# A change to a kernel

A Trainium2 kernel in raw Bass. Each change is traced through the code before it is run; then its result is given, and at the end why.

## The inputs

The reference program's inputs, by name, type and shape:

~~~text
L0_attn_a_hidden_states: float32 [4, 512, 128]
L0_attn_a_Wq: float32 [128, 128]
L0_attn_a_Wk: float32 [128, 128]
L0_attn_a_Wv: float32 [128, 128]
L0_attn_a_Wo: float32 [128, 128]
L0_attn_a_norm_w: float32 [16]
L0_attn_b_W_Q: float32 [128, 128]
L0_attn_b_W_K: float32 [128, 128]
L0_attn_b_W_V: float32 [128, 128]
L0_ffn_Wqkv: float32 [6, 128, 3072]
L0_ffn_q_scale: float32 [6, 64]
L0_ffn_k_scale: float32 [6, 64]
L0_ffn_Wo: float32 [6, 1024, 128]
L0_ffn_ln_g: float32 [6, 128]
L0_ffn_ln_b: float32 [6, 128]
L0_ffn_W1: float32 [6, 128, 682]
L0_ffn_b1: float32 [6, 682]
L0_ffn_W2: float32 [6, 341, 128]
L0_ffn_b2: float32 [6, 128]
~~~

## The kernel

This version passes the check below. Parts that the changes do not touch are left out, as marked.

~~~python
LOG = {}
import numpy as np
def build_hybrid(nc, x_in, tabs, wa, wb, wf, out):
    import math
    from contextlib import ExitStack
    import concourse.bass as bass
    from concourse import mybir
    F32, F32R, BF16 = mybir.dt.float32, mybir.dt.float32r, mybir.dt.bfloat16
    ALU, ACT, AX = mybir.AluOpType, mybir.ActivationFunctionType, mybir.AxisListType
    C = 128
    B, N = 4, 512
    TOK = B * N
    DEPTH, HEADS, DH, WIN = 6, 16, 64, 32
    HQ = 4
    QUADS = HEADS // HQ
    TILES = N // 128
    FF = 341
    FFC = [128, 128, FF - 256]
    EPS = 1e-5
    AH, AD = 8, 16
    LN2 = math.log(2.0)
    ctx = ExitStack()
    with ctx:
        def sb(name, shape, dt=F32, scope=ctx):
            return scope.enter_context(nc.sbuf_tensor(name, shape, dt))
        def sem(name, scope=ctx):
            return scope.enter_context(nc.semaphore(name))
        class Signal:
            def __init__(self, name, per=1, count=1, ahead=0):
                self.sem, self.per, self.count, self.ahead = sem(name), per, count, ahead
        class Steps:
            def __init__(self, eng, step, used=((1, 0),)):
                self.eng, self.step = eng, step
                self.known = {} if isinstance(step, int) else {(m, c): eng.snap(step * m + c) for m, c in used}
            def count(self, sig, at=0):
                key = (sig.count * sig.per, (at + 1 + sig.ahead - sig.count) * sig.per)
                if isinstance(self.step, int):
                    assert self.step * key[0] + key[1] > 0
                    return self.step * key[0] + key[1]
                if key not in self.known:
                    LOG.setdefault(str(self.eng.engine), set()).add(key)
                    self.known[key] = self.eng.snap(self.step * key[0] + key[1])
                return self.known[key]
        ps = ctx.enter_context(nc.psum_tensor("ps", [128, 8, 512], F32))
        xT = sb("xT", [C, TOK])
        zT = sb("zT", [C, TOK])
# ... lines 47 to 84 stand in the diff
                        now = Steps(sp, n + 1, ((1, 0), (16, 0), (32, 0)))
                        for j in range(2):
                            sp.dma_start(w_raw[:, j], wf["wqkv"][bass.ds(n * 2 + j, 1)].rearrange("l c n -> (l c) n")).then_inc(raw_in[j].sem, 16)
                        for j in range(2):
                            sp.wait_ge(lo_done[j].sem, now.count(lo_done[j]))
                            for part, w in enumerate((w_hi, w_lo)):
                                sp.dma_start(split_w[bass.ds(n * 2 + j, 1), part].rearrange("l c n -> (l c) n"), w[:, j].bitcast(F32)).then_inc(split_out[j].sem, 16)
# ... lines 92 to 94 left out
                def _(pool):
                    cleared = sem("a_cleared", scope)
                    nc.gpsimd.memset(zero[:, :], 0.0).then_inc(cleared, 1)
                    pool.wait_ge(cleared, 1)
                    with pool.Fori(0, DEPTH * QUADS // 2) as n:
                        now = Steps(pool, n + 1, ((1, 0), (16, 0), (32, 0)))
                        for j in range(2):
                            pool.wait_ge(raw_in[j].sem, now.count(raw_in[j]))
                            pool.wait_ge(split_out[j].sem, now.count(split_out[j], -1))
                            nc.gpsimd.tensor_tensor(w_hi[:, j], w_raw[:, j], zero[:, :].broadcast_to([C, 6 * 128]), ALU.add).then_inc(hi_done[j].sem, 1)
                            pool.wait_ge(hi_done[j].sem, now.count(hi_done[j]))
# ... lines 106 to 232 stand in the diff
        STEPS = DEPTH * B
        NJ = 3
        NO, SS, FB = (3, 4), (5, 6), 7
        def per_quad(name, per=1, ahead=0):
            return Signal(name, per, QUADS, ahead)
        ORDER = ([("qk", 0, i) for i in range(4)] + [("qk", 1, i) for i in range(4)] + [("v", 0, i) for i in range(TILES)]
                 + [("qk", 2, i) for i in range(4)] + [("v", 1, i) for i in range(TILES)] + [("qk", 3, i) for i in range(4)]
# ... lines 240 to 267 left out
        PE_USES = [(1, -1), (1, 0), (1, 2), *((2, c) for c in range(-2, 1)), (3, -5), (3, -4), (3, -3), (3, 0), *((4, c) for c in range(-4, 2)),
                   (64, -64), (64, -32), *((256, 64 * c) for c in range(-4, 1))]
        ACT_USES = [(1, -1), (32, 32), (2, -1), (2, 0), (3, -5), (3, -4), (3, -3), *((4, c) for c in range(-3, 2))]
        POOL_USES = [*((4, c) for c in range(-4, 1)), *((16, c) for c in range(-12, 1, 4))]
        DVE_USES = [(1, -1), (1, 1), (3, -5), (3, -4), (3, -3), *((4, c) for c in range(-4, 2)), *((8, c) for c in range(-6, 1, 2)),
                    *((256, 64 * c) for c in range(-4, 1))]
        def stage_ffn(phase):
            scope = ExitStack()
            with scope:
                def t(name, shape, dt=F32):
                    return sb(f"f{phase}_" + name, shape, dt, scope=scope)
# ... lines 279 to 283 left out
                mask, ones = t("mask", [128, 768], BF16), t("ones", [128, 128])
                identb = t("identb", [128, 128], BF16)
                xs, xh, x1 = t("xs", [C, N]), t("xh", [C, N], F32R), t("x1", [C, N])
                xl = xs[:, :].bitcast(F32R)
                sq, ab, rn, u = t("sq", [128, 4, N]), t("ab", [128, 2, 4, N]), t("rn", [128, 2, N]), t("u", [128, 4, N])
# ... lines 289 to 295 left out
                consts, zeroed = sem(f"f{phase}_consts", scope), sem(f"f{phase}_zeroed", scope)
                masked, xs_first = sem(f"f{phase}_masked", scope), sem(f"f{phase}_xs_first", scope)
                split_first = sem(f"f{phase}_split_first", scope)
# ... lines 299 to 305 left out
                def steps_of(eng, step):
                    step(FIRST, False, True)
                    with eng.Fori(FIRST + 1, FIRST + STEPS) as s:
                        step(s, True, True)
                    step(FIRST + STEPS, True, False)
# ... lines 311 to 337 left out
                    def step(s, prev, cur, new_layer=None):
                        now = Steps(sp, s + 1, SP_USES)
                        if new_layer is not None:
                            sp.wait_ge(qk_read[3].sem, now.count(qk_read[3], -1))
                            load_qkv(new_layer)
                        next_col = N if not prev else sp.snap((s + 1) % B * N)
                        for k in range(QUADS):
                            if k in (1, 2) and cur:
                                i = k - 1
                                for tile in range(TILES):
                                    sp.wait_ge(v_read[tile].sem, now.count(v_read[tile], i))
                                half = slice(512 * i, 512 * i + 512)
                                sp.dma_start(vs[WIN:128, :, half], v[0:128 - WIN, :, half]).then_inc(vs_dma.sem, 16)
                                sp.dma_start(vs[0:WIN, 1:TILES, half], v[128 - WIN:128, 0:TILES - 1, half]).then_inc(vs_dma.sem, 16)
                            if k == 3 and cur:
                                sp.wait_ge(x2.sem, now.count(x2, -3))
                                sp.wait_ge(qk_ready[3].sem, now.count(qk_ready[3], 3))
                                sp.dma_start(xs[0:64, :], zT[0:64, bass.ds(next_col, N)]).then_inc(xs_done.sem, 16)
                                sp.dma_start(xs[64:128, 1:N], zT[64:128, bass.ds(next_col, N - 1)]).then_inc(xs_done.sem, 16)
                            if k == 3 and new_layer is not None:
                                sp.wait_ge(wo_ready.sem, now.count(wo_ready, -1))
                                load_out(new_layer)
                            if cur:
                                sp.wait_ge(s_ready.sem, now.count(s_ready, k - 1))
                                sp.wait_ge(rope_k.sem, now.count(rope_k, k))
                                for h in range(HQ):
                                    rows = slice(32 * h, 32 * h + 32)
                                    sp.dma_start(kb[rows, :, h, PAD:], ab[rows, k % 2, 2:4, :]).then_inc(k_dma.sem, 16)
                            if cur if k else prev:
                                g = k - 1
                                sp.wait_ge(o_ready[1].sem, now.count(o_ready[1], g - 1))
                                sp.wait_ge(p_tr.sem, now.count(p_tr, g))
                                for w in range(4):
                                    rows = slice(32 * w, 32 * w + 32)
                                    sp.dma_start(tb[rows, w, :], pt[rows, :]).then_inc(t_dma.sem, 16)
                        if new_layer is not None:
                            sp.wait_ge(x2.sem, now.count(x2, -1))
                            load_ff(new_layer)
# ... lines 376 to 410 left out
                                nc.tensor.matmul(bank("qk", g, i), wh[:, g, i, :], xh[:, :], start=True, stop=False)
                                nc.tensor.matmul(bank("qk", g, i), wh[:, g, i, :], xl, start=False, stop=False)
                                nc.tensor.matmul(bank("qk", g, i), wl[:, g, i, :], xh[:, :], start=False, stop=True).then_inc(qk_ready[i].sem, 1)
# ... lines 414 to 508 left out
                            nc.tensor.matmul(f, mean_w[:, :], fs[:, :], start=True, stop=True).then_inc(F["mean"].sem, 1)
# ... lines 510 to 513 left out
                            pe.wait_ge(F["sq"].sem, now.count(F["sq"], -1))
                            nc.tensor.matmul(f, mean_w[:, :], fq[:, :], start=True, stop=True).then_inc(F["var"].sem, 1)
# ... lines 516 to 551 left out
                                nc.scalar.activation(sq[:, i, :], bank("qk", g, i), ACT.Square).then_inc(sq_done.sem, 1)
                                nc.scalar.activation(ab[:, g % 2, i, :], bank("qk", g, i), ACT.Identity, scale=pa[:, g, i:i + 1]).then_inc(qk_read[i].sem, 1)
# ... lines 554 to 588 left out
                            act.wait_ge(F["x1"].sem, now.count(F["x1"], -1))
                            nc.scalar.activation(fs[0:64, :], x1[0:64, :], ACT.Copy).then_inc(fs_done.sem, 1)
                            nc.scalar.activation(fs[64:128, 1:N], x1[64:128, 0:N - 1], ACT.Copy).then_inc(fs_done.sem, 1)
                            act.wait_ge(F["xc"].sem, now.count(F["xc"], -1))
                            nc.scalar.activation(fq[:, :], fc[:, :], ACT.Square).then_inc(F["sq"].sem, 1)
# ... lines 594 to 597 left out
                            act.wait_ge(F["var"].sem, now.count(F["var"], -1))
                            nc.scalar.activation(fq[:, :], ps[:, FB, :], ACT.Ln, bias=EPS).then_inc(F["lnv"].sem, 1)
                            act.wait_ge(F["lnv"].sem, now.count(F["lnv"], -1))
                            nc.scalar.activation(fq[:, :], fq[:, :], ACT.Exp, scale=-0.5).then_inc(F["rstd"].sem, 1)
                            act.wait_ge(F["xn"].sem, now.count(F["xn"], -1))
# ... lines 603 to 628 left out
                    def step(s, prev, cur):
                        now = Steps(pool, s + 1, POOL_USES)
                        for k in range(QUADS):
                            if cur:
                                pool.wait_ge(sq_done.sem, now.count(sq_done, 4 * k + 3))
                                nc.gpsimd.tensor_tensor(sq[:, 0:3:2, :], sq[:, 0:3:2, :], sq[:, 1:4:2, :], ALU.add).then_inc(sq_sum.sem, 1)
                                pool.wait_ge(r_done.sem, now.count(r_done, k))
                                pool.wait_ge(gain.sem, now.count(gain, k))
                                nc.gpsimd.tensor_tensor(ab[:, k % 2, 0:2, :], u[:, 0:2, :], rn[:, 0:1, :].broadcast_to([128, 2, N]), ALU.mult).then_inc(rope_q.sem, 1)
                            if cur if k else prev:
                                g = k - 1
                                pool.wait_ge(p_inv.sem, now.count(p_inv, g))
                                prow = p[:, :].rearrange("p (n k) -> p n k", k=64)
                                nc.gpsimd.tensor_tensor(prow, prow, rs[:, :].unsqueeze(2).broadcast_to([128, 16, 64]), ALU.mult).then_inc(p_norm.sem, 1)
# ... lines 643 to 654 left out
                                nc.vector.tensor_tensor(x1[:, :], zT[:, cols], f, ALU.add).then_inc(F["x1"].sem, 1)
# ... lines 656 to 666 left out
                                dve.wait_ge(F["mean"].sem, now.count(F["mean"], -1))
                                nc.vector.tensor_tensor(fc[:, :], fs[:, :], f, ALU.subtract).then_inc(F["xc"].sem, 1)
# ... lines 669 to 693 left out
                                dve.wait_ge(F["rstd"].sem, now.count(F["rstd"], -1))
                                nc.vector.tensor_tensor(fc[:, :], fc[:, :], fq[:, :], ALU.mult).then_inc(F["xn"].sem, 1)
# ... lines 696 to 721 left out
        def stage_b():
            scope = ExitStack()
            with scope:
                def t(name, shape):
                    return sb("b_" + name, shape, scope=scope)
# ... lines 727 to 752 left out
                        nc.tensor.matmul(ps[:, 0, :], mean_w[:, :], xb[:, :], start=True, stop=True).then_inc(S["mean"].sem, 1)
                        pe.wait_ge(S["sq"].sem, now.count(S["sq"]))
                        nc.tensor.matmul(ps[:, 1, :], mean_w[:, :], sq[:, :], start=True, stop=True).then_inc(S["var"].sem, 1)
                        pe.wait_ge(S["xn"].sem, now.count(S["xn"]))
# ... lines 757 to 760 left out
                        last.then_inc(S["proj"].sem, 1)
                        pe.wait_ge(S["qk"].sem, now.count(S["qk"]))
# ... lines 763 to 765 left out
                        pe.wait_ge(S["st"].sem, now.count(S["st"]))
# ... lines 767 to 772 left out
                        nc.tensor.matmul(ps[:, 0, :], mean_w[:, :], xb[:, :], start=True, stop=True).then_inc(S["mean2"].sem, 1)
                        pe.wait_ge(S["sq2"].sem, now.count(S["sq2"]))
                        nc.tensor.matmul(ps[:, 1, :], mean_w[:, :], sq[:, :], start=True, stop=True).then_inc(S["var2"].sem, 1)
# ... lines 776 to 779 left out
                        act.wait_ge(S["xc"].sem, now.count(S["xc"]))
                        nc.scalar.activation(sq[:, :], xc[:, :], ACT.Square).then_inc(S["sq"].sem, 1)
                        act.wait_ge(S["var"].sem, now.count(S["var"]))
                        nc.scalar.activation(sq[:, :], ps[:, 1, :], ACT.Ln, bias=EPS).then_inc(S["lnv"].sem, 1)
                        act.wait_ge(S["lnv"].sem, now.count(S["lnv"]))
                        nc.scalar.activation(sq[:, :], sq[:, :], ACT.Exp, scale=-0.5).then_inc(S["rstd"].sem, 1)
                        act.wait_ge(S["proj"].sem, now.count(S["proj"]))
                        nc.scalar.activation(v[:, :], ps[:, 6, :], ACT.Copy).then_inc(S["v_sb"].sem, 1)
                        act.wait_ge(S["xc2"].sem, now.count(S["xc2"]))
                        nc.scalar.activation(sq[:, :], xc[:, :], ACT.Square).then_inc(S["sq2"].sem, 1)
                        act.wait_ge(S["var2"].sem, now.count(S["var2"]))
                        nc.scalar.activation(sq[:, :], ps[:, 1, :], ACT.Ln, bias=EPS).then_inc(S["lnv2"].sem, 1)
                        act.wait_ge(S["lnv2"].sem, now.count(S["lnv2"]))
                        nc.scalar.activation(sq[:, :], sq[:, :], ACT.Exp, scale=-0.5).then_inc(S["rstd2"].sem, 1)
                @block.vector
                def _(dve):
# ... lines 796 to 799 left out
                    with dve.Fori(0, B) as b:
                        now = Steps(dve, b + 1, USES)
                        cols = bass.ts(b, N)
                        dve.wait_ge(S["z"].sem, now.count(S["z"], -1))
                        nc.vector.tensor_tensor(xb[:, :], xT[:, cols], zT[:, cols], ALU.add).then_inc(S["x"].sem, 1)
                        dve.wait_ge(S["mean"].sem, now.count(S["mean"]))
                        nc.vector.tensor_tensor(xc[:, :], xb[:, :], ps[:, 0, :], ALU.subtract).then_inc(S["xc"].sem, 1)
                        dve.wait_ge(S["rstd"].sem, now.count(S["rstd"]))
                        nc.vector.tensor_tensor(xn[:, :], xc[:, :], sq[:, :], ALU.mult).then_inc(S["xn"].sem, 1)
                        dve.wait_ge(S["proj"].sem, now.count(S["proj"]))
# ... lines 810 to 813 left out
                            nc.vector.tensor_tensor(qk[:, i, :], rope[:, 2 * i, :], rope[:, 2 * i + 1, :], ALU.add).then_inc(S["qk"].sem, 1)
                        dve.wait_ge(S["scores"].sem, now.count(S["scores"]))
                        for i in range(TILES):
                            nc.vector.tensor_tensor(st[:, i, 128 * i:N], ps[:, 2 + i, 128 * i:N], decay[:, 0:N - 128 * i], ALU.mult).then_inc(S["st"].sem, 1)
                        dve.wait_ge(S["ret"].sem, now.count(S["ret"]))
                        nc.vector.tensor_tensor(xb[:, :], xb[:, :], ps[:, 7, :], ALU.add).then_inc(S["x2"].sem, 1)
                        dve.wait_ge(S["mean2"].sem, now.count(S["mean2"]))
                        nc.vector.tensor_tensor(xc[:, :], xb[:, :], ps[:, 0, :], ALU.subtract).then_inc(S["xc2"].sem, 1)
                        nc.vector.tensor_copy(xT[:, cols], xb[:, :]).then_inc(S["xout"].sem, 1)
                        dve.wait_ge(S["rstd2"].sem, now.count(S["rstd2"]))
                        dve.wait_ge(S["xout"].sem, now.count(S["xout"]))
                        nc.vector.tensor_tensor(zT[:, cols], xc[:, :], sq[:, :], ALU.mult).then_inc(S["z"].sem, 1)
        def finish():
            summed, stored = sem("summed"), sem("stored")
            with nc.Block() as block:
                @block.vector
                def _(dve):
                    for b in range(B):
                        cols = slice(N * b, N * b + N)
                        nc.vector.tensor_tensor(xT[:, cols], xT[:, cols], zT[:, cols], ALU.add).then_inc(summed, 1)
                @block.sync
                def _(sp):
                    for b in range(B):
                        cols = slice(N * b, N * b + N)
                        sp.wait_ge(summed, b + 1)
                        sp.dma_start(out[:, cols], xT[:, cols]).then_inc(stored, 16)
                    sp.wait_ge(stored, 16 * B)
# ... lines 841 to 845 left out
def constants():
    f = np.float32
    C = 128
# ... lines 849 to 856 left out
    half = np.arange(0, dh, 2, dtype=f)
# ... lines 858 to 861 left out
    scale = base.astype(np.float64)[None, :] ** power.astype(np.float64)[:, None]
# ... lines 863 to 870 left out
    t["mask"] = np.concatenate([np.tile(first, (1, 4)), np.tile(later, (1, 8))], 1)
# ... lines 872 to 874 left out
    scale = np.repeat(vec.astype(np.float64)[:, None] ** (pos / f(512.0)).astype(np.float64)[None, :], 2, axis=0)
# ... lines 876 to 882 left out
def kernel(**inputs):
# ... lines 884 to 886 left out
    nc = _bacc.Bacc("TRN2", target_bir_lowering=False, num_devices=1)
    arrays = {}
    def give(name, a):
        a = np.ascontiguousarray(a)
        arrays[name] = a
        return nc.dram_tensor(name, a.shape, _mybir.dt.from_np(a.dtype), kind="ExternalInput").ap()
# ... lines 893 to 900 stand in the diff
    qk = w[:, :, 0:2].transpose(0, 1, 3, 2, 5, 4, 6).reshape(6, 128, 4, 4, 128)
    wf["wqkv"] = give("wqkv", np.concatenate([qk, w[:, :, 2].reshape(6, 128, 4, 2, 128)], 3).transpose(0, 2, 1, 3, 4).reshape(24, 128, 768))
    qs, ks = (np.tile(i["L0_ffn_" + n].reshape(6, 1, 2, 32), (1, 4, 1, 1)).transpose(0, 1, 3, 2).reshape(6, 128, 2) for n in ("q_scale", "k_scale"))
    wf["pa"] = give("pa", np.concatenate([qs, ks], 2))
    wf["wout"] = give("wout", i["L0_ffn_Wo"])
    wf["w1"], wf["w2"] = give("w1", i["L0_ffn_W1"]), give("w2", i["L0_ffn_W2"])
# ... lines 907 to 914 left out
~~~

## The check

Each version is built for the chip and then run in the instruction-level simulator with its race detector on. The run must end, and the outputs must be finite and agree with the reference within bounds. A version can fail by a data race, a semaphore race, a deadlock, NaN or inf, wrong values, a read of memory that it has not written, or a refusal by the build. The simulator fills memory that was never written with NaN and refuses most reads of bytes that still belong to an earlier tile. The race detector takes semaphore waits and drains, with what follows from them, as order. Queue order serves between TensorE's matmuls and transposes, except in the row-tile case below; on another engine it does not order a compute instruction's write after an earlier compute instruction's read, whatever the distance. It also counts as data races, when nothing orders them, two engines on one PSUM bank and 32-partition quadrant, reads included; two matmuls from different row tiles of one tiling mode into one bank and quadrant; and two Pool instructions in which different Q7 cores both read or both write the same 16 partitions, the cores being counted from each operand's start partition. A wait on an engine's compute instruction covers its earlier compute instructions. Most reads of SBUF or PSUM bytes last written under another tensor's name are refused, padding included.

## Change 1, to the kernel above

~~~diff
--- before.py
+++ after.py
@@ -47,38 +47,51 @@
         mean_w = sb("mean_w", [C, C])
         split_w = nc.dram_tensor("split_w", (DEPTH * QUADS, 2, C, 6 * 128), F32, kind="Internal").ap()
         loaded = sem("loaded")
-        n_loaded = [0]
+        loaded_rest = sem("loaded_rest")
         def stage_a():
             scope = ExitStack()
             with scope:
-                def t(name, shape):
-                    return sb("a_" + name, shape, scope=scope)
-                wq, wk, wv, wo = (t(n, [C, C]) for n in ("wq", "wk", "wv", "wo"))
+                def t(name, shape, dt=F32):
+                    return sb("a_" + name, shape, dt, scope)
+                wq, wk, wv_wk, wo = t("wq", [C, C]), t("wk", [C, C]), t("wv_wk", [C, 2 * C]), t("wo", [C, C])
                 headmask, blockmask = t("headmask", [C, AH]), t("blockmask", [C, C])
-                causal, nw, ident = t("causal", [128, 128]), t("nw", [128, AD]), t("ident", [128, 128])
+                causal, nw, ident = t("causal", [128, 128]), t("nw", [C, 1]), t("ident", [128, 128])
                 w_raw, zero = t("w_raw", [C, 2, 6 * 128]), t("zero", [C, 1])
-                w_hi, w_lo = (sb("a_" + n, [C, 2, 6 * 128], F32R, scope) for n in ("w_hi", "w_lo"))
-                xc, sq, rstd, xn = (t(n, [C, 128]) for n in ("xc", "sq", "rstd", "xn"))
-                prj, zc, carry, qz = t("prj", [128, 512]), t("zc", [C, 128]), t("carry", [C, 1]), t("qz", [C, 128])
-                kz, st, state, upd = t("kz", [C, AH, 128]), t("st", [128, AH, 128]), t("state", [C, C]), t("upd", [C, C])
-                den, o, osq, ss, oT = t("den", [128, AH]), t("o", [128, C]), t("osq", [128, C]), t("ss", [128, AH]), t("oT", [C, 128])
-                S = {n: Signal("a_" + n) for n in (
-                    "mean", "xc", "sq", "var", "lnv", "rstd", "xn", "prj", "prj_sb", "zc", "carry", "qz", "kz", "s",
-                    "st", "o", "den", "den1", "denmax", "rden", "upd", "state", "on", "osq", "ss", "lnr", "rr", "on2", "on3",
-                    "oT", "oT_sb", "y", "x", "mean2", "xc2", "sq2", "var2", "lnv2", "rstd2")}
-                S["z"] = Signal("a_z", ahead=1)
+                w_hi, w_lo = t("w_hi", [C, 2, 6 * 128], F32R), t("w_lo", [C, 2, 6 * 128], F32R)
+                xc, sq, xn = t("xc", [C, N]), t("sq", [C, N]), t("xn", [C, N])
+                qk, vk = t("qk", [C, 2, N]), t("vk", [128, TILES, 2 * C])
+                ksum, qz, qm = t("ksum", [C, N]), t("qz", [C, N]), t("qm", [C, TILES, AH, 128])
+                state, den = t("state", [C, TILES, C]), t("den", [128, TILES * AH])
+                st = t("st", [128, 2, AH, 128])
+                o, osq, ss, oT = t("o", [128, N]), t("osq", [128, N]), t("ss", [128, TILES * AH]), t("oT", [C, N])
+                xb, xc2, sq2 = t("xb", [C, N]), t("xc2", [C, N]), t("sq2", [C, N])
+                S = {n: Signal("a_" + n) for n in ("mean", "xc", "sq", "var", "lnv", "rstd", "xn", "proj", "ksum", "qz", "states", "den", "denmax",
+                                                   "rden", "on", "osq", "ss", "lnr", "rr", "on2", "oT", "oT_sb", "y", "x1", "mean2", "xc2", "sq2",
+                                                   "var2", "rstd2", "z")}
+                S.update({n: Signal("a_" + n, ahead=1) for n in ("state", "den1")}, lnv2=Signal("a_lnv2", ahead=2),
+                         qk_sb=Signal("a_qk_sb", 2), vk_sb=Signal("a_vk_sb", 2), qm=Signal("a_qm", TILES))
+                s_tile, st_tile, o_tile = (Signal("a_" + n, 1, TILES) for n in ("s_tile", "st_tile", "o_tile"))
                 raw_in, hi_done, lo_done = ([Signal(f"{n}{j}", per) for j in range(2)] for n, per in (("raw_in", 16), ("hi_done", 1), ("lo_done", 1)))
                 split_out = [Signal(f"split_out{j}", 32, ahead=1) for j in range(2)]
+                PE_USES = [(1, c) for c in range(-1, 1)] + [(2, -2), (2, 0), (4, -4)] + [(4, c) for c in range(-7, -3)]
+                ACT_USES = [(1, -1), (1, 0), (4, -4)]
+                DVE_USES = [(1, -1), (1, 0), (2, 0)] + [(4, c) for c in range(-7, -3)]
+                LOADS = 11
                 block = scope.enter_context(nc.Block())
+                def steps_of(eng, step):
+                    step(0, False, True)
+                    with eng.Fori(1, B) as s:
+                        step(s, True, True)
+                    step(B, True, False)
                 @block.sync
                 def _(sp):
-                    parts = [(xT[:, :], x_in), (mean_w[:, :], tabs["mean_w"]), (ident[:, :], tabs["ident"]),
-                             (wq[:, :], wa["wq"]), (wk[:, :], wa["wk"]), (wv[:, :], wa["wv"]), (wo[:, :], wa["wo"]),
-                             (headmask[:, :], tabs["headmask"]), (blockmask[:, :], tabs["blockmask"]),
-                             (causal[:, :], tabs["causal"]), (nw[:, :], wa["nw"])]
-                    sp.sem_inc(S["z"].sem, 1)
-                    for dst, src in parts:
+                    for sig in (S["state"], S["den1"], S["lnv2"]):
+                        sp.sem_inc(sig.sem, sig.ahead)
+                    for dst, src in ((xT[:, 0:N], x_in[:, 0:N]), (mean_w[:, :], tabs["mean_w"]), (wq[:, :], wa["wq"]), (wk[:, :], wa["wk"]),
+                                     (wv_wk[:, :], wa["wv_wk"]), (headmask[:, :], tabs["headmask"]), (blockmask[:, :], tabs["blockmask"]),
+                                     (causal[:, :], tabs["causal"]), (wo[:, :], wa["wo"]), (nw[:, :], wa["nw"]), (ident[:, :], tabs["ident"])):
                         sp.dma_start(dst, src).then_inc(loaded, 16)
+                    sp.dma_start(xT[:, N:], x_in[:, N:]).then_inc(loaded_rest, 16)
                     for j in range(2):
                         sp.sem_inc(split_out[j].sem, 32)
                     with sp.Fori(0, DEPTH * QUADS // 2) as n:
@@ -106,127 +119,189 @@
                             nc.gpsimd.tensor_tensor(w_lo[:, j], w_raw[:, j], w_hi[:, j].bitcast(F32), ALU.subtract).then_inc(lo_done[j].sem, 1)
                 @block.tensor
                 def _(pe):
-                    pe.wait_ge(loaded, 16 * 11)
-                    with pe.Fori(0, B) as b:
-                        with pe.Fori(0, TILES) as i:
-                            n = b * TILES + i
-                            now = Steps(pe, n + 1)
-                            cols = bass.ts(n, 128)
-                            nc.tensor.matmul(ps[:, 0, 0:128], mean_w[:, :], xT[:, cols], start=True, stop=True).then_inc(S["mean"].sem, 1)
+                    def step(s, prev, cur):
+                        now = Steps(pe, s + 1, PE_USES)
+                        def score(i):
+                            if i == 0:
+                                pe.wait_ge(S["lnv2"].sem, now.count(S["lnv2"], -2))
+                                pe.wait_ge(S["qk_sb"].sem, now.count(S["qk_sb"], -1))
+                                pe.wait_ge(S["qm"].sem, now.count(S["qm"], -1))
+                            else:
+                                pe.wait_ge(st_tile.sem, now.count(st_tile, i - 1 - TILES))
+                            for half in range(2):
+                                last = nc.tensor.matmul(ps[:, 5 + half, :], qk[:, 1, 128 * i:128 * i + 128], qm[:, i, 4 * half:4 * half + 4, :],
+                                                        start=True, stop=True)
+                            last.then_inc(s_tile.sem, 1)
+                        def weigh(i):
+                            if i == 0:
+                                pe.wait_ge(S["vk_sb"].sem, now.count(S["vk_sb"], -1))
+                                pe.wait_ge(S["state"].sem, now.count(S["state"], -1))
+                            pe.wait_ge(st_tile.sem, now.count(st_tile, i - TILES))
+                            nc.tensor.matmul(ps[:, 7, 128 * i:128 * i + 128], qk[:, 0, 128 * i:128 * i + 128], state[:, i, :],
+                                             start=True, stop=False, skip_group_check=True)
+                            for h in range(AH):
+                                last = nc.tensor.matmul(ps[:, 7, 128 * i + AD * h:128 * i + AD * h + AD], st[:, i % 2, h, :], vk[:, i, AD * h:AD * h + AD],
+                                                        start=False, stop=True, skip_group_check=True)
+                            last.then_inc(o_tile.sem, 1)
+                        if cur:
+                            if prev:
+                                pe.wait_ge(loaded_rest, 16)
+                            pe.wait_ge(S["state"].sem, now.count(S["state"], -1))
+                            pe.wait_ge(S["den1"].sem, now.count(S["den1"], -1))
+                            cols = bass.ts(s, N) if prev else slice(0, N)
+                            nc.tensor.matmul(ps[:, 0, :], mean_w[:, :], xT[:, cols], start=True, stop=True).then_inc(S["mean"].sem, 1)
+                        if prev:
+                            score(0)
+                            score(1)
+                        if cur:
                             pe.wait_ge(S["sq"].sem, now.count(S["sq"]))
-                            nc.tensor.matmul(ps[:, 1, 0:128], mean_w[:, :], sq[:, :], start=True, stop=True).then_inc(S["var"].sem, 1)
+                            nc.tensor.matmul(ps[:, 0, :], mean_w[:, :], sq[:, :], start=True, stop=True).then_inc(S["var"].sem, 1)
+                        if prev:
+                            weigh(0)
+                            score(2)
+                        if cur:
                             pe.wait_ge(S["xn"].sem, now.count(S["xn"]))
-                            nc.tensor.matmul(ps[:, 2, 0:128], wq[:, :], xn[:, :], start=True, stop=True)
-                            nc.tensor.matmul(ps[:, 2, 128:256], wk[:, :], xn[:, :], start=True, stop=True)
-                            nc.tensor.matmul(ps[:, 2, 256:384], xn[:, :], wv[:, :], start=True, stop=True)
-                            nc.tensor.matmul(ps[:, 2, 384:512], xn[:, :], wk[:, :], start=True, stop=True).then_inc(S["prj"].sem, 1)
-                            pe.wait_ge(S["prj_sb"].sem, now.count(S["prj_sb"]))
-                            pe.wait_ge(S["kz"].sem, now.count(S["kz"]))
-                            for h in range(AH):
-                                last = nc.tensor.matmul(ps[:, 3 + h // 4, 128 * (h % 4):128 * (h % 4) + 128], kz[:, h, :], prj[:, 0:128],
+                            for i, w in enumerate((wq, wk)):
+                                nc.tensor.matmul(ps[:, 1 + i, :], w[:, :], xn[:, :], start=True, stop=True)
+                            for i in range(TILES):
+                                last = nc.tensor.matmul(ps[:, 3 + i // 2, 256 * (i % 2):256 * (i % 2) + 256], xn[:, 128 * i:128 * i + 128], wv_wk[:, :],
                                                         start=True, stop=True)
-                            last.then_inc(S["s"].sem, 1)
+                            last.then_inc(S["proj"].sem, 1)
+                        if prev:
+                            weigh(1)
+                            score(3)
+                            weigh(2)
+                            weigh(3)
+                        if cur:
+                            pe.wait_ge(S["vk_sb"].sem, now.count(S["vk_sb"]))
+                            for i in range(1, TILES):
+                                for j in range(i):
+                                    last = nc.tensor.matmul(ps[:, 0, 128 * i:128 * i + 128], vk[:, j, C:], vk[:, j, 0:C], start=j == 0, stop=j == i - 1)
+                            last.then_inc(S["states"].sem, 1)
                             pe.wait_ge(S["qz"].sem, now.count(S["qz"]))
-                            nc.tensor.matmul(ps[:, 6, 0:128], prj[:, 384:512], prj[:, 256:384], start=True, stop=True)
-                            nc.tensor.matmul(ps[:, 6, 128:128 + AH], qz[:, :], headmask[:, :], start=True, stop=True).then_inc(S["den"].sem, 1)
-                            pe.wait_ge(S["st"].sem, now.count(S["st"]))
-                            nc.tensor.matmul(ps[:, 5, 0:128], prj[:, 0:128], state[:, :], start=True, stop=False, skip_group_check=True)
-                            for h in range(AH):
-                                last = nc.tensor.matmul(ps[:, 5, AD * h:AD * h + AD], st[:, h, :], prj[:, 256 + AD * h:256 + AD * h + AD],
-                                                        start=False, stop=True, skip_group_check=True)
-                            last.then_inc(S["o"].sem, 1)
-                            pe.wait_ge(S["on3"].sem, now.count(S["on3"]))
-                            nc.tensor.transpose(ps[:, 7, 0:128], o[:, :], ident[:, :]).then_inc(S["oT"].sem, 1)
-                            pe.wait_ge(S["oT_sb"].sem, now.count(S["oT_sb"]))
-                            nc.tensor.matmul(ps[:, 7, 128:256], wo[:, :], oT[:, :], start=True, stop=True).then_inc(S["y"].sem, 1)
-                            pe.wait_ge(S["x"].sem, now.count(S["x"]))
-                            nc.tensor.matmul(ps[:, 0, 0:128], mean_w[:, :], xT[:, cols], start=True, stop=True).then_inc(S["mean2"].sem, 1)
-                            pe.wait_ge(S["sq2"].sem, now.count(S["sq2"]))
-                            nc.tensor.matmul(ps[:, 1, 0:128], mean_w[:, :], sq[:, :], start=True, stop=True).then_inc(S["var2"].sem, 1)
+                            for i in range(TILES):
+                                last = nc.tensor.matmul(ps[:, 1, AH * i:AH * i + AH], qz[:, 128 * i:128 * i + 128], headmask[:, :], start=True, stop=True)
+                            last.then_inc(S["den"].sem, 1)
+                        if prev:
+                            pe.wait_ge(S["on2"].sem, now.count(S["on2"], -1))
+                            for i in range(TILES):
+                                last = nc.tensor.transpose(ps[:, 5, 128 * i:128 * i + 128], o[:, 128 * i:128 * i + 128], ident[:, :])
+                            last.then_inc(S["oT"].sem, 1)
+                            pe.wait_ge(S["oT_sb"].sem, now.count(S["oT_sb"], -1))
+                            nc.tensor.matmul(ps[:, 6, :], wo[:, :], oT[:, :], start=True, stop=True).then_inc(S["y"].sem, 1)
+                            pe.wait_ge(S["x1"].sem, now.count(S["x1"], -1))
+                            nc.tensor.matmul(ps[:, 5, :], mean_w[:, :], xb[:, :], start=True, stop=True).then_inc(S["mean2"].sem, 1)
+                            pe.wait_ge(S["sq2"].sem, now.count(S["sq2"], -1))
+                            nc.tensor.matmul(ps[:, 6, :], mean_w[:, :], sq2[:, :], start=True, stop=True).then_inc(S["var2"].sem, 1)
+                    pe.wait_ge(loaded, 16 * LOADS)
+                    steps_of(pe, step)
                 @block.scalar
                 def _(act):
+                    def step(s, prev, cur):
+                        now = Steps(act, s + 1, ACT_USES)
+                        if cur:
+                            act.wait_ge(S["xc"].sem, now.count(S["xc"]))
+                            nc.scalar.activation(sq[:, :], xc[:, :], ACT.Square).then_inc(S["sq"].sem, 1)
+                            act.wait_ge(S["var"].sem, now.count(S["var"]))
+                            nc.scalar.activation(sq[:, :], ps[:, 0, :], ACT.Ln, bias=EPS).then_inc(S["lnv"].sem, 1)
+                            act.wait_ge(S["lnv"].sem, now.count(S["lnv"]))
+                            nc.scalar.activation(sq[:, :], sq[:, :], ACT.Exp, scale=-0.5).then_inc(S["rstd"].sem, 1)
+                            act.wait_ge(S["proj"].sem, now.count(S["proj"]))
+                            if prev:
+                                act.wait_ge(o_tile.sem, now.count(o_tile, -1))
+                            for i in range(2):
+                                nc.scalar.activation(qk[:, i, :], ps[:, 1 + i, :], ACT.Copy).then_inc(S["qk_sb"].sem, 1)
+                            for i in range(2):
+                                nc.scalar.activation(vk[:, 2 * i:2 * i + 2, :], ps[:, 3 + i, :].rearrange("p (t n) -> p t n", t=2), ACT.Copy).then_inc(S["vk_sb"].sem, 1)
+                        if prev:
+                            act.wait_ge(S["on"].sem, now.count(S["on"], -1))
+                            nc.scalar.activation(osq[:, :], o[:, :], ACT.Square).then_inc(S["osq"].sem, 1)
+                            act.wait_ge(S["ss"].sem, now.count(S["ss"], -1))
+                            nc.scalar.activation(ss[:, :], ss[:, :], ACT.Ln, bias=EPS, scale=1.0 / AD).then_inc(S["lnr"].sem, 1)
+                            act.wait_ge(S["lnr"].sem, now.count(S["lnr"], -1))
+                            nc.scalar.activation(ss[:, :], ss[:, :], ACT.Exp, scale=-0.5).then_inc(S["rr"].sem, 1)
+                        if cur:
+                            act.wait_ge(S["den"].sem, now.count(S["den"]))
+                            nc.scalar.activation(den[:, :], ps[:, 1, 0:TILES * AH], ACT.Abs).then_inc(S["den1"].sem, 1)
+                        if prev:
+                            act.wait_ge(S["oT"].sem, now.count(S["oT"], -1))
+                            nc.scalar.activation(oT[:, :], ps[:, 5, :], ACT.Identity, scale=nw[:, 0:1]).then_inc(S["oT_sb"].sem, 1)
+                            act.wait_ge(S["xc2"].sem, now.count(S["xc2"], -1))
+                            nc.scalar.activation(sq2[:, :], xc2[:, :], ACT.Square).then_inc(S["sq2"].sem, 1)
+                            act.wait_ge(S["var2"].sem, now.count(S["var2"], -1))
+                            nc.scalar.activation(sq2[:, :], ps[:, 6, :], ACT.Ln, bias=EPS).then_inc(S["lnv2"].sem, 1)
+                            act.wait_ge(S["lnv2"].sem, now.count(S["lnv2"], -1))
+                            nc.scalar.activation(sq2[:, :], sq2[:, :], ACT.Exp, scale=-0.5).then_inc(S["rstd2"].sem, 1)
                     act.preload_act_table_set("natural_log_exp_and_others")
-                    with act.Fori(0, B * TILES) as n:
-                        now = Steps(act, n + 1)
-                        act.wait_ge(S["xc"].sem, now.count(S["xc"]))
-                        nc.scalar.activation(sq[:, :], xc[:, :], ACT.Square).then_inc(S["sq"].sem, 1)
-                        act.wait_ge(S["var"].sem, now.count(S["var"]))
-                        nc.scalar.activation(rstd[:, :], ps[:, 1, 0:128], ACT.Ln, bias=EPS).then_inc(S["lnv"].sem, 1)
-                        act.wait_ge(S["lnv"].sem, now.count(S["lnv"]))
-                        nc.scalar.activation(rstd[:, :], rstd[:, :], ACT.Exp, scale=-0.5).then_inc(S["rstd"].sem, 1)
-                        act.wait_ge(S["prj"].sem, now.count(S["prj"]))
-                        nc.scalar.activation(prj[:, :], ps[:, 2, :], ACT.Copy).then_inc(S["prj_sb"].sem, 1)
-                        act.wait_ge(S["den"].sem, now.count(S["den"]))
-                        nc.scalar.activation(den[:, :], ps[:, 6, 128:128 + AH], ACT.Abs).then_inc(S["den1"].sem, 1)
-                        act.wait_ge(S["on"].sem, now.count(S["on"]))
-                        nc.scalar.activation(osq[:, :], o[:, :], ACT.Square).then_inc(S["osq"].sem, 1)
-                        act.wait_ge(S["ss"].sem, now.count(S["ss"]))
-                        nc.scalar.activation(ss[:, :], ss[:, :], ACT.Ln, bias=EPS, scale=1.0 / AD).then_inc(S["lnr"].sem, 1)
-                        act.wait_ge(S["lnr"].sem, now.count(S["lnr"]))
-                        nc.scalar.activation(ss[:, :], ss[:, :], ACT.Exp, scale=-0.5).then_inc(S["rr"].sem, 1)
-                        act.wait_ge(S["oT"].sem, now.count(S["oT"]))
-                        nc.scalar.activation(oT[:, :], ps[:, 7, 0:128], ACT.Copy).then_inc(S["oT_sb"].sem, 1)
-                        act.wait_ge(S["xc2"].sem, now.count(S["xc2"]))
-                        nc.scalar.activation(sq[:, :], xc[:, :], ACT.Square).then_inc(S["sq2"].sem, 1)
-                        act.wait_ge(S["var2"].sem, now.count(S["var2"]))
-                        nc.scalar.activation(rstd[:, :], ps[:, 1, 0:128], ACT.Ln, bias=EPS).then_inc(S["lnv2"].sem, 1)
-                        act.wait_ge(S["lnv2"].sem, now.count(S["lnv2"]))
-                        nc.scalar.activation(rstd[:, :], rstd[:, :], ACT.Exp, scale=-0.5).then_inc(S["rstd2"].sem, 1)
+                    act.wait_ge(loaded, 16 * LOADS)
+                    steps_of(act, step)
                 @block.vector
                 def _(dve):
-                    dve.wait_ge(loaded, 16 * 11)
-                    reset = sem("a_reset", scope)
-                    with dve.Fori(0, B) as b:
-                        nc.vector.memset(carry[:, :], 0.0).then_inc(reset, 1)
-                        nc.vector.memset(state[:, :], 0.0).then_inc(reset, 1)
-                        resets = dve.snap((b + 1) * 2)
-                        with dve.Fori(0, TILES) as i:
-                            n = b * TILES + i
-                            now = Steps(dve, n + 1, ((1, 0), (1, 1)))
-                            dve.wait_ge(reset, resets)
-                            cols = bass.ts(n, 128)
-                            dve.wait_ge(S["z"].sem, now.count(S["z"], -1))
+                    heads = lambda a: a.rearrange("p (g d) -> p g d", d=AD)
+                    def step(s, prev, cur):
+                        now = Steps(dve, s + 1, DVE_USES)
+                        col = (bass.ts(s, N), bass.ts(s - 1, N)) if prev and cur else (slice(0, N), slice(TOK - N, TOK))
+                        def mask(i):
+                            dve.wait_ge(s_tile.sem, now.count(s_tile, i - TILES))
+                            if i >= 2:
+                                dve.wait_ge(o_tile.sem, now.count(o_tile, i - 2 - TILES))
+                            nc.vector.tensor_tensor(st[:, i % 2], ps[:, 5:7, :].rearrange("p a (h q) -> p (a h) q", q=128),
+                                                    causal[:, :].unsqueeze(1).broadcast_to([128, AH, 128]), ALU.mult).then_inc(st_tile.sem, 1)
+                        if cur:
                             dve.wait_ge(S["mean"].sem, now.count(S["mean"]))
-                            nc.vector.tensor_tensor(xc[:, :], xT[:, cols], ps[:, 0, 0:128], ALU.subtract).then_inc(S["xc"].sem, 1)
+                            nc.vector.tensor_tensor(xc[:, :], xT[:, col[0]], ps[:, 0, :], ALU.subtract).then_inc(S["xc"].sem, 1)
+                        if prev:
+                            mask(0)
+                            mask(1)
+                        if cur:
                             dve.wait_ge(S["rstd"].sem, now.count(S["rstd"]))
-                            nc.vector.tensor_tensor(xn[:, :], xc[:, :], rstd[:, :], ALU.mult).then_inc(S["xn"].sem, 1)
-                            dve.wait_ge(S["prj_sb"].sem, now.count(S["prj_sb"]))
-                            nc.vector.tensor_tensor_scan(zc[:, :], prj[:, 128:256], prj[:, 128:256], carry[:, :], ALU.add, ALU.bypass).then_inc(S["zc"].sem, 1)
-                            nc.vector.tensor_tensor(kz[:, :, :], prj[:, 128:256].unsqueeze(1).broadcast_to([C, AH, 128]),
-                                                    headmask[:, :].unsqueeze(2).broadcast_to([C, AH, 128]), ALU.mult).then_inc(S["kz"].sem, 1)
-                            dve.wait_ge(S["zc"].sem, now.count(S["zc"]))
-                            nc.vector.tensor_copy(carry[:, :], zc[:, 127:128]).then_inc(S["carry"].sem, 1)
-                            nc.vector.tensor_tensor(qz[:, :], prj[:, 0:128], zc[:, :], ALU.mult).then_inc(S["qz"].sem, 1)
-                            dve.wait_ge(S["s"].sem, now.count(S["s"]))
-                            nc.vector.tensor_tensor(st[:, :, :], ps[:, 3:5, :].rearrange("p a (h q) -> p (a h) q", q=128),
-                                                    causal[:, :].unsqueeze(1).broadcast_to([128, AH, 128]), ALU.mult).then_inc(S["st"].sem, 1)
+                            nc.vector.tensor_tensor(xn[:, :], xc[:, :], sq[:, :], ALU.mult).then_inc(S["xn"].sem, 1)
+                        if prev:
+                            mask(2)
+                            mask(3)
+                            dve.wait_ge(o_tile.sem, now.count(o_tile, -1))
+                            dve.wait_ge(S["rden"].sem, now.count(S["rden"], -1))
+                            nc.vector.tensor_tensor(heads(o[:, :]), heads(ps[:, 7, :]), den[:, :].unsqueeze(2).broadcast_to([128, TILES * AH, AD]),
+                                                    ALU.mult).then_inc(S["on"].sem, 1)
+                        if cur:
+                            dve.wait_ge(S["qk_sb"].sem, now.count(S["qk_sb"]))
+                            nc.vector.tensor_tensor_scan(ksum[:, :], qk[:, 1, :], qk[:, 1, :], 0.0, ALU.add, ALU.bypass).then_inc(S["ksum"].sem, 1)
+                            dve.wait_ge(S["ksum"].sem, now.count(S["ksum"]))
+                            nc.vector.tensor_tensor(qz[:, :], qk[:, 0, :], ksum[:, :], ALU.mult).then_inc(S["qz"].sem, 1)
+                        if prev:
+                            dve.wait_ge(S["osq"].sem, now.count(S["osq"], -1))
+                            nc.vector.tensor_reduce(ss[:, :], heads(osq[:, :]), AX.X, ALU.add).then_inc(S["ss"].sem, 1)
+                        if cur:
+                            for i in range(TILES):
+                                nc.vector.tensor_tensor(qm[:, i], qk[:, 0, 128 * i:128 * i + 128].unsqueeze(1).broadcast_to([C, AH, 128]),
+                                                        headmask[:, :].unsqueeze(2).broadcast_to([C, AH, 128]), ALU.mult).then_inc(S["qm"].sem, 1)
+                                if prev and i == 0:
+                                    dve.wait_ge(S["rr"].sem, now.count(S["rr"], -1))
+                                    nc.vector.tensor_tensor(heads(o[:, :]), heads(o[:, :]), ss[:, :].unsqueeze(2).broadcast_to([128, TILES * AH, AD]),
+                                                            ALU.mult).then_inc(S["on2"].sem, 1)
+                            dve.wait_ge(S["states"].sem, now.count(S["states"]))
+                            nc.vector.tensor_tensor(state[:, 1:, :], ps[:, 0, C:].rearrange("p (t n) -> p t n", t=TILES - 1),
+                                                    blockmask[:, :].unsqueeze(1).broadcast_to([C, TILES - 1, C]), ALU.mult).then_inc(S["state"].sem, 1)
                             dve.wait_ge(S["den1"].sem, now.count(S["den1"]))
                             nc.vector.tensor_scalar_max(den[:, :], den[:, :], 1.0).then_inc(S["denmax"].sem, 1)
-                            nc.vector.tensor_tensor(upd[:, :], ps[:, 6, 0:128], blockmask[:, :], ALU.mult).then_inc(S["upd"].sem, 1)
-                            dve.wait_ge(S["upd"].sem, now.count(S["upd"]))
-                            dve.wait_ge(S["o"].sem, now.count(S["o"]))
-                            nc.vector.tensor_tensor(state[:, :], state[:, :], upd[:, :], ALU.add).then_inc(S["state"].sem, 1)
                             dve.wait_ge(S["denmax"].sem, now.count(S["denmax"]))
                             nc.vector.reciprocal(den[:, :], den[:, :]).then_inc(S["rden"].sem, 1)
-                            dve.wait_ge(S["rden"].sem, now.count(S["rden"]))
-                            nc.vector.tensor_tensor(o[:, :].rearrange("p (h d) -> p h d", d=AD), ps[:, 5, 0:128].rearrange("p (h d) -> p h d", d=AD),
-                                                    den[:, :].unsqueeze(2).broadcast_to([128, AH, AD]), ALU.mult).then_inc(S["on"].sem, 1)
-                            dve.wait_ge(S["osq"].sem, now.count(S["osq"]))
-                            nc.vector.tensor_reduce(ss[:, :], osq[:, :].rearrange("p (h d) -> p h d", d=AD), AX.X, ALU.add).then_inc(S["ss"].sem, 1)
-                            dve.wait_ge(S["rr"].sem, now.count(S["rr"]))
-                            nc.vector.tensor_tensor(o[:, :].rearrange("p (h d) -> p h d", d=AD), o[:, :].rearrange("p (h d) -> p h d", d=AD),
-                                                    ss[:, :].unsqueeze(2).broadcast_to([128, AH, AD]), ALU.mult).then_inc(S["on2"].sem, 1)
-                            dve.wait_ge(S["on2"].sem, now.count(S["on2"]))
-                            nc.vector.tensor_tensor(o[:, :].rearrange("p (h d) -> p h d", d=AD), o[:, :].rearrange("p (h d) -> p h d", d=AD),
-                                                    nw[:, :].unsqueeze(1).broadcast_to([128, AH, AD]), ALU.mult).then_inc(S["on3"].sem, 1)
-                            dve.wait_ge(S["y"].sem, now.count(S["y"]))
-                            nc.vector.tensor_tensor(xT[:, cols], xT[:, cols], ps[:, 7, 128:256], ALU.add).then_inc(S["x"].sem, 1)
-                            dve.wait_ge(S["mean2"].sem, now.count(S["mean2"]))
-                            nc.vector.tensor_tensor(xc[:, :], xT[:, cols], ps[:, 0, 0:128], ALU.subtract).then_inc(S["xc2"].sem, 1)
-                            dve.wait_ge(S["rstd2"].sem, now.count(S["rstd2"]))
-                            dve.wait_ge(S["state"].sem, now.count(S["state"]))
-                            dve.wait_ge(S["carry"].sem, now.count(S["carry"]))
-                            nc.vector.tensor_tensor(zT[:, cols], xc[:, :], rstd[:, :], ALU.mult).then_inc(S["z"].sem, 1)
+                        elif prev:
+                            dve.wait_ge(S["rr"].sem, now.count(S["rr"], -1))
+                            nc.vector.tensor_tensor(heads(o[:, :]), heads(o[:, :]), ss[:, :].unsqueeze(2).broadcast_to([128, TILES * AH, AD]),
+                                                    ALU.mult).then_inc(S["on2"].sem, 1)
+                        if prev:
+                            dve.wait_ge(S["y"].sem, now.count(S["y"], -1))
+                            nc.vector.tensor_tensor(xb[:, :], xT[:, col[1]], ps[:, 6, :], ALU.add).then_inc(S["x1"].sem, 1)
+                            dve.wait_ge(S["mean2"].sem, now.count(S["mean2"], -1))
+                            nc.vector.tensor_tensor(xc2[:, :], xb[:, :], ps[:, 5, :], ALU.subtract).then_inc(S["xc2"].sem, 1)
+                            nc.vector.tensor_copy(xT[:, col[1]], xb[:, :])
+                            dve.wait_ge(S["rstd2"].sem, now.count(S["rstd2"], -1))
+                            nc.vector.tensor_tensor(zT[:, col[1]], xc2[:, :], sq2[:, :], ALU.mult).then_inc(S["z"].sem, 1)
+                    nc.vector.memset(state[:, 0, :], 0.0)
+                    dve.wait_ge(loaded, 16 * LOADS)
+                    dve.wait_ge(loaded_rest, 16)
+                    steps_of(dve, step)
         PAD = WIN
         NORM_FLOOR_INV = 1e12
         PRE = 24
@@ -893,8 +968,9 @@
     i = {k: np.asarray(v) for k, v in inputs.items()}
     x = give("x", i["L0_attn_a_hidden_states"].reshape(-1, 128).T)
     tabs = {k: give("t_" + k, v) for k, v in constants().items()}
-    wa = {"wq": give("wq", i["L0_attn_a_Wq"].T), "wk": give("wk", i["L0_attn_a_Wk"].T), "wv": give("wv", i["L0_attn_a_Wv"].T),
-          "wo": give("wo", i["L0_attn_a_Wo"].T), "nw": give("nw", np.tile(i["L0_attn_a_norm_w"][None, :], (128, 1)))}
+    wqT, wkT, wvT = (i["L0_attn_a_" + n].T for n in ("Wq", "Wk", "Wv"))
+    wa = {"wq": give("wq", wqT), "wk": give("wk", wkT), "wv_wk": give("wv_wk", np.concatenate([wvT, wkT], 1)),
+          "wo": give("wo", i["L0_attn_a_Wo"].T), "nw": give("nw", np.tile(i["L0_attn_a_norm_w"], 8)[:, None])}
     wb = {n: give("ret_" + n, i["L0_attn_b_W_" + n[1].upper()]) for n in ("wq", "wk", "wv")}
     wf = {}
     w = i["L0_ffn_Wqkv"].reshape(6, 128, 3, 4, 4, 2, 32)
~~~

### Trace

1. Hunks in order.
- Hunk 1: new semaphore `loaded_rest`; stage A tiles widened to whole batches; `state` [C,4,128], `qm`, two-slot `st`; `state`, `den1` preset to 1, `lnv2` to 2; `xT` loaded in two DMAs.
- Hunk 2, PE: pipelined `step(s, prev, cur)`. Bank 0 holds mean, var, states; banks 1-2 q, k, then den in 1; banks 3-4 vk; banks 5-6 scores, transposes, y, mean2, var2; bank 7 o.
- Hunk 2, ACT and DVE: the same pipeline; `memset(state[:, 0, :], 0.0)` and `tensor_copy(xT[:, col[1]], xb)` carry no increment; the `reset` semaphore and the scan carry are removed.
- Hunk 3: host arrays `wv_wk` [128,256] and `nw` [128,1].

2. Counts. With step = s+1, `count(sig, at)` = (step·count + at + 1 + ahead − count)·per. For plain signals, at=0 gives s+1 and at=−1 gives s. `state` at −1 gives s+1: the preset plus s writes. `lnv2` at −2 gives s+1. At s=1 that is 2, the preset; at s=2 it is 3, batch 0's Ln; at s=4 it is 5, batch 2's Ln. `st_tile` at i−4 gives 4(s−1)+i+1. In the static steps the smallest values are 1 at step 1 (`state`, `den1`), so the assert holds. The list holds 11 DMAs on `loaded`, matching `LOADS`.

3. Do the waits form a cycle? Step s=1 interleaves as follows. PE mean; DVE xc; PE score(0); DVE mask(0); PE score(1); mask(1); ACT sq; PE var, weigh(0), score(2); ACT Ln, Exp; DVE xn, mask(2), which needs `o_tile` 1 from weigh(0). Then PE proj, weigh(1), score(3); mask(3); weigh(2), weigh(3); ACT qk and vk copies after `o_tile` 4; DVE on, ksum, qz; PE states, den; ACT osq; DVE ss; ACT rr; DVE on2. After that come the transposes, oT_sb, y, x1, mean2, xc2, sq2, var2, lnv2, rstd2, z. Each wait's producer precedes it, and step 4 is the prev-only subset, so the chain runs to the end.

4. The unsignalled memset. Its first reader is `matmul(..., state[:, i, :])` in weigh(0) at s=1, after `S["state"]` ≥ 2. That value comes from the later DVE instruction writing `state[:, 1:, :]`. A wait on an engine's compute instruction covers its earlier compute instructions, so the memset is ordered before the read.

5. Bank 0. Mean waits on `state`, so the DVE read of `ps[:, 0, C:]` is done. Var waits on `sq`, which follows `xc`. States waits on `vk_sb`, an ACT instruction later than the Ln that read the bank. The accumulation runs group by group: i=2 is j=0 start, j=1 add; i=3 is start, add, add. The Trainium skill, PSUM — Partial Sum Buffer, states that a start clears bits over the bank but not data, so only an open group would be harmed. Each earlier group is finished when the next starts.

6. Banks 1-4. Proj(s) writes bank 1 after the step's opening wait on `den1`, which covers the Abs read and the earlier qk and vk copies on ACT. The den matmuls wait on `qz`, which follows `qk_sb` at 2(s+1), meaning both copies are done.

7. Banks 5-6. Is the `lnv2` count one batch short? Score(0) at s=2 scores batch 1, and the last bank 6 use before it is batch 0's Ln, count 3, which is what is waited for. That Ln follows var2, sq2 and xc2, so the DVE reads of banks 5 and 6 are covered as well. Score(i>0) waits for mask(i−1). The transposes wait on `on2`, later on DVE than mask(3). y waits on `oT_sb`, mean2 on `x1` and follows y's wait, and var2 waits on `sq2`, which follows xc2 and x1.

8. Bank 7. Weigh(i) opens with start=True, which clears the bits and sets its 128 columns; the eight head matmuls then add. Weigh(0) of the next batch waits on `state`, issued on DVE after `on`, the bank's reader. DVE reads only after `o_tile` 4s, and no further weigh comes before that `state` wait.

9. SBUF write after read, across engines.
- `qk`, `vk`: ACT waits `o_tile` 4s, covering all scores, weighs and the earlier states matmuls. The DVE reads of `qk` (ksum, qz, qm) precede xn(s), which proj waits on.
- `qm`, `state`: DVE has waited on `o_tile` −1 before `on`.
- `st`: mask(i≥2) waits for weigh(i−2); masks 0 and 1 follow the previous step's `o_tile` wait.
- `den`: Abs waits on `den`, which follows `qz`, later on DVE than `on`.
- `sq`: the Square waits on xc(s), after xn(s−1); Ln waits on var.
- `osq`, `oT`, `sq2`: ordered by `on`, `oT` and `xc2`, each later than the previous reader on the signalling engine.

10. Same-engine cases on DVE, where queue order does not order a write after a read.
- `xc(s+1)` after xn(s): DVE waited `qk_sb`, which descends from proj and `xn`.
- `ksum` rewritten after qz(s−1): `den1` descends from `qz`.
- `o` written by `on` after on2 and the transposes: `y` descends from both. `ss` reduce after on2's read of `ss`: the same `y` wait.
- `xc2` written after z(s−1) read it: the `mean2` wait descends from x1, a DVE instruction later than z, which covers it.
- `xb` written by x1 at step s+1 after the unsignalled copy at step s read it: DVE waits on mean(s+1) first. Does that descend from anything after the copy? Mean waits on `state`(s), issued before the copy, so it does not. The wait on `y` descends from `on2` at step s+1, later on DVE than the copy, and this closes it.
- The copy reads `xb` after `mean2`, which descends from `x1`. It writes `xT[:, col[1]]`, read by x1, by xc a step earlier and by the PE mean; `mean2` covers all three. PE reads of `xT` at the next step touch other columns.

11. Loads. ACT reads `nw` after `loaded` ≥ 176. PE waits on `loaded_rest` from s=1, DVE before its first step. The last copy and the last z are handed to the next stage at the block's end; the lines that join the stages are left out.

12. Values. Scores use k as stationary and head-masked q as moving, giving [key, query] as before, so `causal` keeps its orientation. State i is the sum over j<i of kᵀv times `blockmask`. The scan over 512 columns from 0.0 equals the carried scan. After the transpose, partition h·16+d needs norm_w[d], which `np.tile(norm_w, 8)` supplies. `col` at s=0 is batch 0 and at s=4 batch 3.

13. Legality and space. Every matmul output is at most 512 fp32 in one bank; each DVE instruction has at most one PSUM input. SBUF per partition: xT and zT 16 KiB, weight staging 18, `qm` 16, `st` 8, `qk` and `vk` 8, `state` 2, eleven [128,512] tiles 22, small tiles about 5. The total is near 95 KiB, far below 208. Semaphores grow by a few. The USES lists snap more registers (PE 9, DVE 7) but fewer than the FFN lists; PE keys (1,0), (1,−1), (2,−2), (2,0), (4,−4), (4,−7..−4) are all listed. The Trainium skill does not say how many registers an engine has.

14. Weighing. No cycle, unordered pair or value fault appears in the printed lines. The riskiest new access is the rewrite of `xb` after the unsignalled `tensor_copy`, closed by `dve.wait_ge(S["y"].sem, ...)` through `on2`. Residual risk lies in builder checks and the stage hand-over. The forecast is a pass.

Verdict before the run: it passes the check (chance of passing: 66 in 100).

### Result

The version passed the check.

## Why change 1 passed

A near version failed with a data race:

~~~text
PsumBankConflict: PSUM bank conflict (core 0): DVE READ(ps) and the earlier PE WRITE(ps) both use PSUM bank 0, partitions 0-31, and nothing orders them: the earlier instruction is PE instruction #18 and engine DVE is only synchronized with PE instructions through #14.
Prior Instruction I-169 :  PE Matmult out=[dt.float32@ps_set+24:[[4096, 128], [1, 8]]] in=[dt.float32@a_headmask_set:[[8, 128], [1, 8]], dt.float32@a_qz_set+384:[[512, 128], [1, 128]]] start_tensor_calc=True stop_tensor_calc=True tile_size=(128, 128) tile_position=(0, 0)  update:S[a_den]++1
[cut]
~~~

From that version to this one:

~~~diff
--- before.py
+++ after.py
@@ -181,5 +181,5 @@
                             pe.wait_ge(S["qz"].sem, now.count(S["qz"]))
                             for i in range(TILES):
-                                last = nc.tensor.matmul(ps[:, 0, AH * i:AH * i + AH], qz[:, 128 * i:128 * i + 128], headmask[:, :], start=True, stop=True)
+                                last = nc.tensor.matmul(ps[:, 1, AH * i:AH * i + AH], qz[:, 128 * i:128 * i + 128], headmask[:, :], start=True, stop=True)
                             last.then_inc(S["den"].sem, 1)
                         if prev:
@@ -223,5 +223,5 @@
                         if cur:
                             act.wait_ge(S["den"].sem, now.count(S["den"]))
-                            nc.scalar.activation(den[:, :], ps[:, 0, 0:TILES * AH], ACT.Abs).then_inc(S["den1"].sem, 1)
+                            nc.scalar.activation(den[:, :], ps[:, 1, 0:TILES * AH], ACT.Abs).then_inc(S["den1"].sem, 1)
                         if prev:
                             act.wait_ge(S["oT"].sem, now.count(S["oT"], -1))
~~~

The tightest place is the PSUM bank of the `den` matmuls. PE issues them after the states matmuls and waits only on `S["qz"]`. Meanwhile DVE reads `ps[:, 0, C:]` for `state[:, 1:, :]` after waiting only on `S["states"]`. Neither side orders those two. The passing version writes `ps[:, 1, AH * i:AH * i + AH]`. Bank 1's earlier reader, the `qk` copy on ACT, is covered because `qz` follows the `qk_sb` wait, and the Abs read is covered by PE's wait on `S["den1"]` before the next projection.

The near version wrote `den` into bank 0. Its message names I-169, the matmul of `a_qz_set+384` and `a_headmask_set` into `ps_set+24`: the i=3 den matmul (128·3, 8·3). It is PE instruction #18, while DVE is synchronized through #14, four earlier, the last states matmul. The DVE reader's line is cut from the message, but the only DVE read of bank 0 that follows the wait on `S["states"]` in that step is the `state` instruction. Columns 0-31 and 128-511 are disjoint, but the check counts two engines on one bank and quadrant as a race. The Trainium skill, PSUM — Partial Sum Buffer, states the same for the chip: different addresses in one bank and quadrant still collide. The simulator pass settles nothing about a chip run (not run).

The trace in hindsight. Steps 5 and 6 decided it: bank 0 holds only mean, var and states, and the `den` writes into bank 1 close through `qz`, `qk_sb` and `den1`. Step 13 is false in "Semaphores grow by a few": the change replaces 41 semaphores (40 in `S` and `reset`) with 40 (36 in `S`, `s_tile`, `st_tile`, `o_tile` and `loaded_rest`), one fewer. Its count of eleven [128,512] tiles holds. Step 14 ranked the `xb` rewrite as riskiest and did not single out the bank choice for `den`. Step 11 rested on left-out lines for the stage hand-over, and step 13 left the register count open; the pass settles both for the build and the simulator.

To carry over. When a raw Bass change packs several matmul outputs into one PSUM bank, check each PE write against every other engine's read of that bank and quadrant, even at disjoint columns. A reader's wait covers only the PE instructions up to the one it waited on, not those issued after.
